# A change to a kernel

A Trainium2 kernel in raw Bass. Each change is traced through the code before it is run; then its result is given, and at the end why.

## The inputs

From the reference program:

~~~python
kernel_name = 'mk_xattn_seq_d1_seqx_r8_9db978'
~~~

The reference program's inputs, by name, type and shape:

~~~text
x: float32 [8, 56, 256]
ctx_2048: float32 [8, 1500, 256]
L0_xattn_ln1_scale: float32 [256]
L0_xattn_ln1_offset: float32 [256]
L0_xattn_wq1: float32 [256, 2048]
L0_xattn_bq1: float32 [2048]
L0_xattn_wk1: float32 [256, 2048]
L0_xattn_bk1: float32 [2048]
L0_xattn_wv1: float32 [256, 2048]
L0_xattn_bv1: float32 [2048]
L0_xattn_wo1: float32 [2048, 256]
L0_xattn_bo1: float32 [256]
L0_xattn_bias_k1: float32 [1, 1, 16, 128]
L0_xattn_bias_v1: float32 [1, 1, 16, 128]
L0_xattn_ln2_scale: float32 [256]
L0_xattn_ln2_offset: float32 [256]
L0_xattn_wq2: float32 [256, 2048]
L0_xattn_bq2: float32 [2048]
L0_xattn_wk2: float32 [256, 2048]
L0_xattn_bk2: float32 [2048]
L0_xattn_wv2: float32 [256, 2048]
L0_xattn_bv2: float32 [2048]
L0_xattn_wo2: float32 [2048, 256]
L0_xattn_bo2: float32 [256]
L0_xattn_bias_k2: float32 [1, 1, 16, 128]
L0_xattn_bias_v2: float32 [1, 1, 16, 128]
L0_xattn_ln_mlp_scale: float32 [256]
L0_xattn_ln_mlp_offset: float32 [256]
L0_xattn_w_fc1: float32 [256, 1024]
L0_xattn_b_fc1: float32 [1024]
L0_xattn_w_fc2: float32 [1024, 256]
L0_xattn_b_fc2: float32 [256]
~~~

## The kernel

This version passes the check below. Parts that the changes do not touch are left out, as marked.

~~~python
import concourse.bass as bass
from concourse import mybir
from contextlib import ExitStack
F32 = mybir.dt.float32
F32R = mybir.dt.float32r
ALU = mybir.AluOpType
ACT = mybir.ActivationFunctionType
X = mybir.AxisListType.X
ds = bass.ds
LAYERS, B, Q, D, H, K, T, F = 2, 8, 56, 256, 16, 128, 1500, 1024
P = 128
DC = D // P
ROWS = B * Q
RG = 4
RGP = ROWS // RG
FLAT = Q * H
TILES = FLAT // P
TQ = P // H
# ... lines 19 to 28 left out
GT = (4, 3)
# ... lines 30 to 32 left out
SUB_LAG, PV_LAG = 14, 17
FIRST_SUMS = {17: (), 18: (), 19: (0, 1), 20: (2, 3)}
AHEAD = 2
FIRST_WIDE = 18
# ... lines 37 to 43 stand in the diff
TURNED = GROUPS - 1
TURN_STEP = 7
NAT_W = 2 * D + 2
FT = F // P
QUADS = H // 4
JOBS = 2 * H
SCALE = float(K) ** -0.5
LN_EPS = 1e-5
HI, LO = 0, 1
TERMS = ((HI, HI), (HI, LO), (LO, HI))
COL_LN = 0
COL_BQ = COL_LN + 3 * 2 * DC
COL_BV = COL_BQ + LAYERS * H
COL_B1 = COL_BV + LAYERS * H
N_COLS = COL_B1 + FT
INIT = 4
LN_CHAIN = 5
EXTRA = 80
LAST_HEAD = (H - 1) * TQ
# ... lines 63 to 65 left out
def build(nc, x_rows, ctx_nat, ctx_tr, weights, cols, out_bias, head_rows, value_rows,
          ident_in, mask_in, pick_in, dk_rows, lb_flat, out):
    stack = ExitStack()
    with stack:
        place_at = [(nc.sbuf_base + 63) // 64 * 64]
        def sb(name, shape, dtype):
            size = 4
            for n in shape[1:]:
                size *= n
            at = place_at[0]
            place_at[0] += (size + 31) // 32 * 32
            return nc.alloc_sbuf_tensor_at(name, shape, dtype, offset=at)
        def sem(name):
            return stack.enter_context(nc.semaphore(name))
# ... lines 80 to 85 left out
        filler = sb("filler", [P, P], F32)
# ... lines 87 to 90 left out
        mx_part = sb("mx_part", [P, BLOCKS, GT[0] * BLOCKS], F32)
        mx_all = sb("mx_all", [P, GT[0] * BLOCKS], F32)
        g_cols = sb("g_cols", [P, DC, H], F32)
        g_parts = sb("g_parts", [P, 2, DC, H], F32R)
        cq = sb("cq", [H, LAYERS], F32)
        dv = sb("dv", [EXTRA, LAYERS, K], F32)
        mask = sb("mask", [EXTRA, H], F32)
        pick = sb("pick", [P, TQ, EXTRA], F32)
# ... lines 99 to 105 stand in the diff
        ln_r = sb("ln_r", [RGP, RG], F32)
        ln_b = sb("ln_b", [RGP, RG], F32)
        p80 = sb("p80", [EXTRA, ROWS], F32R)
        at_turn = place_at[0]
# ... lines 110 to 116 stand in the diff
        slots = [sb("slots0", [XT, NCT, GT[0] * P], F32)]
        at_slots1 = place_at[0]
        slots.append(sb("slots1", [XT, NCT, GT[1] * P], F32))
        at_qs = place_at[0]
        qs = [sb("qs0", [P, 2, DC, GT[0] * P], F32R)]
        at_qs1 = place_at[0]
        qs.append(sb("qs1", [P, 2, DC, GT[1] * P], F32R))
        at_max = place_at[0]
        t_max = [sb(f"t_max{h}", [P, GT[h] * P], F32) for h in range(HALVES)]
# ... lines 126 to 162 left out
        psum = stack.enter_context(nc.psum_tensor("psum", [P, 8 * BANK], F32))
        bank = [psum[:, i * BANK:(i + 1) * BANK] for i in range(8)]
# ... lines 165 to 173 left out
        QP_BANK = [[bank[5], bank[6]], [bank[7], bank[2]]]
        C_BANK = [bank[0], bank[1], bank[7], bank[2]]
        Y_BANK = [bank[3], bank[4], bank[6], bank[5]]
        zeroed, filled = sem("zeroed"), sem("filled")
        x_in = [sem(f"x_in{g}") for g in range(RG)]
        tables_in, consts_in, bo_in = sem("tables_in"), sem("consts_in"), sem("bo_in")
        setup_step = sem("setup_step")
        cq_step, cq_ready, dv_ready = sem("cq_step"), sem("cq_ready"), sem("dv_ready")
        nat_in, tr_in = sem("nat_in"), sem("tr_in")
        nat_hi, nat_lo, tr_hi, tr_lo = sem("nat_hi"), sem("nat_lo"), sem("tr_hi"), sem("tr_lo")
        w_in = [sem(f"w_in{u}") for u in range(4)]
        w_hi, w_lo, w_used = sem("w_hi"), sem("w_lo"), sem("w_used")
        hrow_in, vrow_in = sem("hrow_in"), sem("vrow_in")
# ... lines 187 to 193 stand in the diff
        qp_mm, qp_out = sem("qp_mm"), sem("qp_out")
        lb_mm, lb_rows_ready, lb_written = sem("lb_mm"), sem("lb_rows_ready"), sem("lb_written")
        slot_row_in = [sem(f"slot_row_in{h}") for h in range(HALVES)]
        max_row_in = [sem(f"max_row_in{h}") for h in range(HALVES)]
        qs_hi, qs_lo = sem("qs_hi"), sem("qs_lo")
        first_qs_hi, first_qs_lo = sem("first_qs_hi"), sem("first_qs_lo")
        most_qs_hi = sem("most_qs_hi")
        s_mm, copied, max_done = sem("s_mm"), sem("copied"), sem("max_done")
# ... lines 202 to 204 left out
        sub_done, exp_hi, exp_done = sem("sub_done"), sem("exp_hi"), sem("exp_done")
        pt_lo, pv_mm = sem("pt_lo"), sem("pv_mm")
        rden_ready, pn_ready = sem("rden_ready"), sem("pn_ready")
        on_act, on_dve = sem("on_act"), sem("on_dve")
        ot_mm, ot_out, ot_last = sem("ot_mm"), sem("ot_out"), sem("ot_last")
        turned, moved = sem("turned"), sem("moved")
        pn_picked = sem("pn_picked")
        dv80_step, p80_hi, p80_lo = sem("dv80_step"), sem("p80_hi"), sem("p80_lo")
        dvm_ready, oth_early, oth_hi, oth_lo = sem("dvm_ready"), sem("oth_early"), sem("oth_hi"), sem("oth_lo")
        oth_used = sem("oth_used")
        c_mm, c_hi, c_lo, g32_ready = sem("c_mm"), sem("c_hi"), sem("c_lo"), sem("g32_ready")
        y_mm, xb_ready, saved, x_ready = sem("y_mm"), sem("xb_ready"), sem("saved"), sem("x_ready")
        out_written = sem("out_written")
        settled = sem("settled")
        N_TABLES, N_CONSTS = 2, 2
        def settle(eng):
# ... lines 221 to 233 stand in the diff
                eng.sem_inc(counter, INIT)
        qt_tiles = qt[:].rearrange("p n c r -> p c n r")
        def head_rows_of(h):
            return qt[:].rearrange("p n c (h e) -> p c n h e", h=H, e=TQ)[:, :, :, ds(h, 1)].rearrange(
# ... lines 238 to 240 left out
        def by_tile(ap):
            return ap.rearrange("p c (n e) -> p c n e", e=TQ)
# ... lines 243 to 253 left out
        def as_f32(ap):
            return ap.bitcast(F32)
# ... lines 256 to 265 left out
        def scores(h, k, first=False):
# ... lines 267 to 272 left out
        def last_head(ap):
            return ap.rearrange("p c (n r) -> p c n r", r=P)[:, :, :, LAST_HEAD:P]
# ... lines 275 to 284 left out
        def _(sp):
# ... lines 286 to 304 left out
            def load_nat(batch, n, p):
                sp.wait_ge(nat_lo, INIT + n)
                settle(sp)
                sp.dma_start(nat_stage[:], ctx_nat[ds(batch, 1), ds(p, 1)].rearrange(
                    "a b t c d -> (a b t) c d")).then_inc(nat_in, 16)
            def load_tr(batch, n, p):
                sp.wait_ge(tr_lo, INIT + n)
# ... lines 312 to 321 left out
            sp.wait_ge(zeroed, INIT + 1)
# ... lines 323 to 328 left out
            for l in range(LAYERS):
# ... lines 330 to 334 left out
                for quad in range(QUADS - 1):
                    for u in range(4):
                        load_weight(l * JOBS + quad * 4 + (u + 4), u, l * H + quad * 4 + (u + 1))
                        head = quad * 4 + u
                        if l == 0 and head == 1:
                            load_nat(0, 0, 0)
                        if l == 0 and head - 4 in TR_HEADS[:2]:
                            load_tr(0, TR_HEADS.index(head - 4) + 1, TR_HEADS.index(head - 4) + 1)
                    if quad + 1 < QUADS - 1:
                        load_dk_rest(l, quad + 1)
# ... lines 345 to 351 stand in the diff
                    if not first:
                        sp.wait_ge(mt_turned, INIT + l * GROUPS + b * 2 + (h - 1))
                        settle(sp)
                    sp.dma_start(t_max[h][CT:XT, :], extra_row(b, h)).then_inc(max_row_in[h], 16)
                    if not first:
                        sp.wait_ge(pt_lo, INIT + l * LAYER_STEPS + b * STEPS + (h * NCT - STEPS + 1))
                        settle(sp)
# ... lines 359 to 372 left out
                def batch_loads(b, first, last):
# ... lines 374 to 395 left out
                    if not last:
                        load_nat(batch_at(l, b + 1), nat + PIECES, 0)
                        load_tr(batch_at(l, b + 1), tr + 3, 3)
                sp.wait_ge(lb_rows_ready, INIT + l + 1)
                sp.dma_start(lb_flat[l:l + 1, :].rearrange("a (n h e) -> (a h) n e", h=H, e=TQ),
                             lb_rows[:].rearrange("h (n e) -> h n e", e=TQ)).then_inc(lb_written, 16)
                sp.wait_ge(lb_written, l * 16 + 16)
# ... lines 403 to 408 stand in the diff
                    sp.dma_start(mask[:], mask_in).then_inc(consts_in, 16)
                    sp.dma_start(pick[:], pick_in).then_inc(consts_in, 16)
                batch_loads(0, True, False)
# ... lines 412 to 414 left out
                sp.wait_ge(pt_lo, INIT + l * LAYER_STEPS + (LAYER_STEPS - NCT))
                settle(sp)
# ... lines 417 to 433 left out
        def _(pool):
            def weight_lo(job, u):
                pool.wait_ge(w_hi, INIT + job + 1)
                settle(pool)
                nc.gpsimd.tensor_tensor(w[u][:, LO, :], w_raw[u][:], as_f32(w[u][:, HI, :]),
                                        ALU.subtract).then_inc(w_lo, 1)
            def nat_part_lo(n, p):
# ... lines 441 to 444 left out
                nc.gpsimd.tensor_tensor(lo_part, nat_stage[:], as_f32(hi_part), ALU.subtract).then_inc(nat_lo, 1)
            def tr_part_lo(n, p):
                hi_part, lo_part = piece_views(p)[2:]
                pool.wait_ge(tr_hi, INIT + n + 1)
                settle(pool)
                nc.gpsimd.tensor_tensor(lo_part, tr_stage[:], as_f32(hi_part), ALU.subtract).then_inc(tr_lo, 1)
            def split_q(b, h, half, n):
                src = qt_tiles[:, half, ds(b * TILES + h * GT[0], GT[h])]
                nc.gpsimd.tensor_copy(of_tiles(qs[h][:, HI, half]), src).then_inc(qs_hi, 1)
                pool.wait_ge(qs_hi, INIT + n + 1)
# ... lines 455 to 463 stand in the diff
            nc.gpsimd.memset(nat[96:P, 0, :], 0.0).then_inc(setup_step, 1)
            pool.wait_ge(setup_step, INIT + 2)
            settle(pool)
            nc.gpsimd.memset(nat[:, :, D:D + 2], 1.0).then_inc(setup_step, 1)
            pool.wait_ge(setup_step, INIT + 3)
            settle(pool)
# ... lines 470 to 475 stand in the diff
                weight_lo(u, u)
            pool.wait_ge(h_lo, INIT + DC)
            for u in range(2, 4):
                weight_lo(u, u)
            for l in range(LAYERS):
# ... lines 481 to 492 left out
                def weights_lo(b, i, h, c):
                    pool.wait_ge(exp_done, INIT + l * LAYER_STEPS + b * STEPS + (i + 1))
                    settle(pool)
                    nc.gpsimd.tensor_tensor(split_weights(h, LO, c), logits(h, c),
                                            as_f32(split_weights(h, HI, c)), ALU.subtract).then_inc(pt_lo, 1)
                def batch_steps(b, first, last):
                    pieces = l * KEPT + b * PIECES
                    for k in range(STEPS):
                        i, h, c = lagging(k, SUB_LAG)
                        if i >= 0 or not first:
                            weights_lo(b, i, h, c)
                        if k in SPLIT_SECOND:
                            half = SPLIT_SECOND.index(k)
                            if half == 0:
                                pool.wait_ge(s_mm, INIT + l * LAYER_STEPS + b * STEPS + 1)
# ... lines 508 to 514 stand in the diff
                            nat_part_lo(pieces + p, p)
                        if k in TR_STEPS and not last:
                            p = TR_STEPS.index(k)
                            tr_part_lo(pieces + PIECES + p, p)
                        if k + STEPS in TR_STEPS and not first:
                            p = TR_STEPS.index(k + STEPS)
# ... lines 521 to 534 left out
                pool.wait_ge(pt_lo, INIT + (l + 1) * LAYER_STEPS)
# ... lines 536 to 538 left out
                nc.gpsimd.tensor_copy(dv80[:], dv_l).then_inc(dv80_step, 1)
                pool.wait_ge(dv80_step, INIT + l * 2 + 1)
                settle(pool)
                nc.gpsimd.tensor_tensor(dv80[32:64], dv_l[32:64], as_f32(dv80[32:64]),
                                        ALU.subtract).then_inc(dv80_step, 1)
                pool.wait_ge(dv80_step, INIT + l * 2 + 2)
                def mask_values(h, u):
                    nc.gpsimd.tensor_tensor(dvm[u][:], as_f32(dv80[:]), mask[:, ds(h, 1)].to_broadcast([EXTRA, K]),
                                            ALU.mult).then_inc(dvm_ready, 1)
# ... lines 548 to 551 left out
                weight_lo(l * JOBS + (H + 1), 1)
                pool.wait_ge(oth_lo, INIT + l * H + 2)
                for u in range(2, 4):
                    weight_lo(l * JOBS + (H + u), u)
                with pool.Fori(0, QUADS - 1) as quad:
                    for u in range(4):
                        weight_lo(l * JOBS + quad * 4 + (H + 4 + u), u)
                        pool.wait_ge(c_mm, INIT + l * H + quad * 4 + (u + 1))
                        settle(pool)
# ... lines 561 to 566 stand in the diff
                    weight_lo((l + 1) * JOBS + u, u)
            for u in range(4):
                weight_lo(LAYERS * JOBS + 4 + u, u)
        @block.tensor
        def _(pe):
            mm = nc.tensor.matmul
            def keep_busy(n):
                for _ in range(n):
                    mm(IDLE_BANK[:, 0:P], filler[:], filler[:], start=True, stop=True)
            def norm_transposes(m):
                for g in range(RG):
                    pe.wait_ge(xn_act if g % 2 else xn_dve, INIT + m * (RG // 2) + g // 2 + 1)
# ... lines 579 to 584 left out
            def first_blocks(m, job, banks, done):
# ... lines 586 to 588 left out
                pe.wait_ge(w_hi, INIT + job + 2)
                for c in range(DC):
                    pe.wait_ge(h_hi, INIT + m * DC + c + 1)
                    for u in range(2):
                        term(u, HI, HI, c)
                for u in range(2):
                    pe.wait_ge(w_lo, INIT + job + u + 1)
# ... lines 596 to 607 left out
            def project(out_bank, u, job, moving, ready, more):
                pe.wait_ge(w_hi, INIT + job + 1)
                for a, m in TERMS:
                    if (a, m) == (LO, HI):
                        pe.wait_ge(w_lo, INIT + job + 1)
# ... lines 613 to 619 left out
            def queries(u, n, job):
                pe.wait_ge(q_lo, INIT + n - 3)
                project(Q_BANK[u][:, 0:ROWS], u, job, lambda m, c: ht[:, m, c, :], None, False).then_inc(q_mm, 1)
            def carried_queries(u, n):
# ... lines 624 to 627 left out
                pe.wait_ge(qp_out, INIT + 2 * (n - 1))
                pe.wait_ge(q_hi, INIT + n + 1)
                for c in range(DC):
                    for a in (HI, LO):
                        term(a, HI, c)
                pe.wait_ge(q_lo, INIT + n + 1)
                for c in range(DC):
                    term(HI, LO, c).then_inc(qp_mm if c == 0 else w_used, 1)
            def score_chunk(h, c, k, first, first_of=None):
                R = GT[h] * P
                terms = [(half, a, m) for half in range(DC) for a, m in TERMS]
                if first_of is not None:
# ... lines 640 to 646 stand in the diff
            def context_of_high(h, c, j, out_bank):
                hi = split_weights(h, HI, c)[:, j * P:(j + 1) * P]
                mm(out_bank[:, 0:D + 2], hi, ctx_nat_hi(c), start=(c == 0), stop=False, skip_group_check=True)
                mm(out_bank[:, 0:D], hi, ctx_nat_lo(c), start=False, stop=False, skip_group_check=True)
            def context_of_low(h, c, j, out_bank):
                lo = split_weights(h, LO, c)[:, j * P:(j + 1) * P]
# ... lines 653 to 661 left out
            def head_context(u, n, job, extra):
                s = u % 2
                pe.wait_ge(c_lo, INIT + n - 3)
                if extra:
                    project(C_BANK[u][:, 0:ROWS], u, job, lambda m, c: oth[s][:, m, c, :],
                            ((oth_hi, INIT + n + 1), (oth_lo, INIT + n + 1)), True).then_inc(oth_used, 1)
                    pe.wait_ge(dvm_ready, INIT + n + 1)
                    mm(C_BANK[u][:, 0:ROWS], dvm[u][:], p80[:], start=False, stop=True).then_inc(c_mm, 1)
                else:
                    project(C_BANK[u][:, 0:ROWS], u, job, lambda m, c: ht[:, m, c, :], None, False).then_inc(c_mm, 1)
            def first_contexts(n, job):
# ... lines 673 to 677 left out
                for u in range(2):
                    pe.wait_ge(dvm_ready, INIT + n + u + 1)
                    mm(C_BANK[u][:, 0:ROWS], dvm[u][:], p80[:], start=False, stop=True).then_inc(c_mm, 1)
# ... lines 681 to 720 left out
            for l in range(LAYERS):
# ... lines 722 to 737 left out
                pe.wait_ge(saved, INIT + l * RG)
# ... lines 739 to 743 left out
                def group_contexts(b, i, h, c, out_banks, tail_exp):
                    if h == 0 and c % PCT == 0:
                        pe.wait_ge(nat_lo, INIT + l * KEPT + b * PIECES + (i // STEPS) * PIECES + c // PCT + 1)
                    order = (3, 0, 1, 2) if h == 0 else range(GT[h])
                    if tail_exp is not None:
                        pe.wait_ge(exp_hi, INIT + l * SUB_LAG + tail_exp + 1)
                    else:
                        pe.wait_ge(pt_lo, INIT + l * LAYER_STEPS + b * STEPS + (i + 1))
                    for j in order:
                        if c == 0 and j == 3:
                            pe.wait_ge(on_dve, INIT + l * (3 * B) + b * 3 + (i // STEPS) * 3 - 1)
                        elif c == 0 and out_banks is O_LAST and j < 2:
                            pe.wait_ge(copied, INIT + (l + 1) * LAYER_STEPS)
                        elif c == 0 and out_banks is O_LAST:
                            pe.wait_ge(on_act, INIT + (l + 1) * (2 * GROUPS) - 3)
                        elif c == 0 and j in (0, 2):
                            pe.wait_ge(on_act, INIT + l * (2 * GROUPS) + b * 4 + (i // NCT) * 2 + j // 2 - 1)
# ... lines 761 to 765 left out
                    if tail_exp is not None:
                        pe.wait_ge(pt_lo, INIT + l * LAYER_STEPS + b * STEPS + (i + 1))
# ... lines 768 to 770 left out
                def batch_steps(b, first, tail):
                    for k in range(PV_LAG if tail else STEPS):
                        h, c = divmod(k, NCT)
                        before = (b - 1 if h == 0 else b, 1 - h)
                        group = l * GROUPS + b * 2 + h
                        if not tail:
                            banks = len(FIRST_BANKS) if first and k < FIRST_WIDE else len(S_BANK)
                            if not (first and k < banks):
                                pe.wait_ge(copied, INIT + l * LAYER_STEPS + b * STEPS + (k + 1 - banks))
                            if c == 0 and not (first and h == 0):
                                pe.wait_ge(qs_lo, INIT + l * (2 * GROUPS - 2) + b * 4 + 2 * h)
                            if h == 0 and c % PCT == 0:
                                pe.wait_ge(tr_lo, INIT + l * KEPT + b * PIECES + c // PCT + 1)
# ... lines 784 to 793 left out
                pe.wait_ge(on_act, INIT + (l + 1) * (2 * GROUPS) - 2)
                pe.wait_ge(on_dve, INIT + (l + 1) * (3 * B) - 1)
                residual(l)
                pe.wait_ge(on_act, INIT + (l + 1) * (2 * GROUPS) - 1)
                pe.wait_ge(on_dve, INIT + (l + 1) * (3 * B))
                context_transposes(0, 2, OT_BANK)
                pe.wait_ge(on_act, INIT + (l + 1) * (2 * GROUPS))
# ... lines 801 to 817 left out
            pe.wait_ge(c_lo, INIT + LAYERS * H - 2)
            first_blocks(LAYERS, LAYERS * JOBS, C_BANK, c_mm)
            output_quad(LAYERS * H, LAYERS * JOBS, False, True, False)
            output_quad(LAYERS * H + 4, LAYERS * JOBS + 4, False, False, True)
        @block.scalar
        def _(act):
            go = nc.scalar.activation
            def weight_hi(job, u, n_raw):
# ... lines 826 to 834 stand in the diff
                    go(xn[:, g, :], Y_BANK[g][0:RGP, 0:D] if m else xres[:, g, :], ACT.Identity,
                       bias=ln_b[:, g:g + 1], scale=ln_r[:, g:g + 1]).then_inc(xn_act, 1)
            def norm(m):
                at = m * (2 * DC) + COL_LN
                act.wait_ge(xt_mm, INIT + m * DC + DC)
                go(ht[:, HI, 0, :], LN_BANK[0][:, 0:ROWS], ACT.Identity, bias=col[:, ds(at + DC, 1)],
                   scale=col[:, ds(at, 1)]).then_inc(h_hi, 1)
                act.wait_ge(h32_ready, INIT + m * DC + 1)
                go(ht[:, HI, 1, :], ht32[:, 1, :], ACT.Copy).then_inc(h_hi, 1)
            for g in range(2, RG):
                act.dma_start(xres[:, g], x_rows[:, g]).then_inc(x_in[g], 16)
# ... lines 846 to 861 stand in the diff
                first_at = batch_at(l, 0) * TILES
                def query_hi(u, h):
# ... lines 864 to 869 stand in the diff
                        if not (last_quad and u == 3):
                            query_hi((u + 1) % 4, quad * 4 + (u + 1))
                        if u == 0:
                            weight_hi(l * JOBS + quad * 4 + 3, 3, l * 8 + quad)
                        elif not last_quad:
                            weight_hi(l * JOBS + quad * 4 + (u + 3), u - 1, l * 8 + quad + 1)
                        if last_quad and u == 3:
                            act.wait_ge(qp_out, INIT + l * (2 * H) + 2 * (H - 1))
                            act.wait_ge(gp_used, INIT + (l + 1) * H)
                            for half in range(DC):
# ... lines 880 to 898 stand in the diff
                    rounded = go(split_weights(h, HI, c), logits(h, c), ACT.Exp)
                    if tail:
                        rounded.then_inc(exp_hi, 1)
                    go(logits(h, c), logits(h, c), ACT.Exp).then_inc(exp_done, 1)
                def normalized(b, h, out_banks):
                    act.wait_ge(rden_ready, INIT + l * GROUPS + b * 2 + (h + 1))
                    act.wait_ge(turned, INIT + l * TURNED + b * 2 + h)
                    for j in range(0, GT[h], 2):
                        go(on[:, j], out_banks[j][:, 0:D + 2], ACT.Copy,
                           scale=rden[:, ds(batch_at(l, b) * TILES + (h * GT[0] + j), 1)]).then_inc(on_act, 1)
                def copy_first(n):
# ... lines 910 to 916 left out
                    go(slot(h, c), scores(h, n, True), ACT.Copy).then_inc(copied, 1)
                def batch_steps(b, first, tail):
                    for k in range(PV_LAG if tail else STEPS):
# ... lines 920 to 933 left out
                        if not first and not tail:
# ... lines 935 to 938 left out
                            go(slot(h, c), scores(h, k), ACT.Copy).then_inc(copied, 1)
# ... lines 940 to 947 left out
                for s in range(2):
                    go(by_tile(oth[s][:, HI])[:, :, early], head_rows_of(s)[:, :, early],
                       ACT.Copy).then_inc(oth_early, 1)
# ... lines 951 to 955 left out
                go(qt_tiles[:, :, last_at - GT[1]:last_at - 1],
                   OT_BANK[:, 0:DC * 2 * P].rearrange("p (c n r) -> p c n r", c=DC, r=P), ACT.Copy).then_inc(ot_out, 1)
                act.wait_ge(ot_out, INIT + l + 1)
                act.wait_ge(ot_last, INIT + l + 1)
                act.wait_ge(moved, INIT + (l + 1) * (TURNED * MOVES * 16))
                for s in range(2):
                    go(by_tile(oth[s][:, HI])[:, :, late], head_rows_of(s)[:, :, late],
                       ACT.Copy).then_inc(oth_hi, 1)
                act.wait_ge(pn_picked, INIT + l + 1)
                go(p80[:].rearrange("p (t e) -> p t e", e=TQ), PICK_BANK[0:EXTRA, 0:ROWS].rearrange(
                    "p (e t) -> p t e", e=TQ), ACT.Copy).then_inc(p80_hi, 1)
                def context_hi(h, s, free):
                    act.wait_ge(oth_used, INIT + free)
                    go(by_tile(oth[s][:, HI]), head_rows_of(h), ACT.Copy).then_inc(oth_hi, 1)
                def head_context(u, h):
                    act.wait_ge(c_mm, INIT + l * H + h + 1)
                    go(cs[u][:, HI, :], C_BANK[u][:, 0:ROWS], ACT.Identity,
                       bias=col[:, ds(l * H + h + COL_BV, 1)]).then_inc(c_hi, 1)
# ... lines 974 to 976 left out
                def output_quad(quad, first_quad, last_quad):
                    for u in range(4):
                        if first_quad and u == 0:
                            weight_hi(l * JOBS + (H + 4), 0, l * 8 + 5)
                        if not (last_quad and u >= 2):
# ... lines 982 to 999 stand in the diff
                    go(xres[:, g, :], Y_BANK[g][0:RGP, 0:D], ACT.Copy).then_inc(saved, 1)
            def gelu(f):
                n = LAYERS * H + f
                act.wait_ge(c_mm, INIT + n + 1)
                act.wait_ge(c_lo, INIT + n - 1)
                go(g32[f % 2][:], C_BANK[f % 4][:, 0:ROWS], ACT.Gelu,
                   bias=col[:, COL_B1 + f:COL_B1 + f + 1]).then_inc(g32_ready, 1)
                act.wait_ge(g32_ready, INIT + f + 1)
                go(cs[f % 4][:, HI, :], g32[f % 2][:], ACT.Copy).then_inc(c_hi, 1)
# ... lines 1009 to 1013 left out
        def _(dve):
            V = nc.vector
            def rows_of(m, g):
                return Y_BANK[g][0:RGP, 0:D] if m else xres[:, g, :]
            def statistics(m, g):
                V.bn_stats(ln_stat[:, g, :], rows_of(m, g)).then_inc(ln_stats, 1)
            def aggregate(m, g):
                dve.wait_ge(ln_stats, INIT + m * RG + g + 1)
                V.bn_aggr(ln_mv[:, g, :], ln_stat[:, g, :]).then_inc(ln_aggr, 1)
            def norm(m, while_waiting):
# ... lines 1024 to 1031 stand in the diff
                dve.wait_ge(ln_chain, INIT + base + 3)
                V.scalar_tensor_tensor(ln_r[:], ln_u[:], 1.5, ln_y[:], ALU.add, ALU.mult).then_inc(ln_chain, 1)
                dve.wait_ge(ln_chain, INIT + base + 4)
                V.scalar_tensor_tensor(ln_b[:], ln_mv[:, :, 0], -1.0, ln_r[:], ALU.mult, ALU.mult).then_inc(ln_chain, 1)
# ... lines 1036 to 1042 stand in the diff
                    dve.wait_ge(xt_mm, INIT + m * DC + DC)
                    if c == 0:
                        dve.wait_ge(h_hi, INIT + m * DC + 1)
                    at = m * (2 * DC) + (COL_LN + c)
                    V.tensor_scalar(ht32[:, c, :], LN_BANK[c][:, 0:ROWS], col[:, ds(at, 1)], col[:, ds(at + DC, 1)],
                                    ALU.mult, ALU.add).then_inc(h32_ready, 1)
                dve.wait_ge(h32_ready, INIT + m * DC + DC)
                for c in range(DC):
                    dve.wait_ge(h_hi, INIT + m * DC + c + 1)
                    V.tensor_tensor(ht[:, LO, c, :], ht32[:, c, :], as_f32(ht[:, HI, c, :]),
                                    ALU.subtract).then_inc(h_lo, 1)
            def add_bias(m):
                dve.wait_ge(bo_in, m * 16 + 16)
                dve.wait_ge(saved, INIT + m * RG)
# ... lines 1057 to 1066 left out
            def rows_complete(n, jobs, g):
                if g < RG - 1:
                    dve.wait_ge(y_mm, INIT + n * (RG - 1) + g + 1)
                else:
                    dve.wait_ge(w_used, INIT + jobs)
# ... lines 1072 to 1078 left out
            def output_sum():
                dve.wait_ge(xb_ready, INIT + LAYERS * RG + RG)
                for g in range(RG):
                    rows_complete(LAYERS, LAYERS * JOBS + FT, g)
                    V.tensor_tensor(xres[:, g, :], Y_BANK[g][0:RGP, 0:D], xres[:, g, :], ALU.add).then_inc(x_ready, 1)
            def key_bias_product(m, h, u, n_raw, first):
# ... lines 1085 to 1087 left out
                V.tensor_tensor(g_prod[s][:], w_raw[u][:, 0:DC * K].rearrange("p (c k) -> p c k", c=DC),
                                dk.rearrange("p (a k) -> p a k", a=1).to_broadcast([P, DC, K]),
                                ALU.mult).then_inc(gp_ready, 1)
                dve.wait_ge(gp_ready, INIT + m * H + h + 1)
                V.tensor_reduce(g_cols[:, :, ds(h, 1)], g_prod[s][:], X, ALU.add).then_inc(gp_used, 1)
            def bias_differences():
                dve.wait_ge(hrow_in, 16)
                V.tensor_tensor(hdiff[:], hrow[:, 0], hrow[:, 1], ALU.subtract).then_inc(dk_ready, 1)
                dve.wait_ge(dk_ready, INIT + 1)
                V.tensor_tensor(hprod[:], hdiff[:], hrow[:, 2], ALU.mult).then_inc(cq_step, 1)
                dve.wait_ge(cq_step, INIT + 1)
                V.tensor_reduce(cq[:], hprod[:], X, ALU.add).then_inc(cq_ready, 1)
            def value_difference():
                dve.wait_ge(vrow_in, 3 * 16)
                V.tensor_tensor(dv[:], vrow[:, 0], vrow[:, 1], ALU.subtract).then_inc(dv_ready, 1)
            V.memset(filler[:], 0.0).then_inc(filled, 1)
# ... lines 1104 to 1108 left out
            norm(0, bias_differences)
            value_difference()
            for l in range(LAYERS):
                first_at = batch_at(l, 0) * TILES
                def query_lo(u, h):
                    dve.wait_ge(q_hi, INIT + l * H + h + 1)
                    V.scalar_tensor_tensor(qh[u][:, LO, :], Q_BANK[u][:, 0:ROWS], col[:, ds(l * H + h + COL_BQ, 1)],
                                           as_f32(qh[u][:, HI, :]), ALU.add, ALU.subtract).then_inc(q_lo, 1)
# ... lines 1117 to 1129 stand in the diff
                            key_bias_product(l, quad * 4 + (u + 2), (u + 2) % 4, l * 8 + quad + (u + 2) // 4, False)
                        if l == 0 and h in TR_HEADS:
                            tr_part_hi(TR_HEADS.index(h), TR_HEADS.index(h))
                        if l == 0 and h in NAT_HEADS:
                            nat_part_hi(NAT_HEADS.index(h), NAT_HEADS.index(h))
# ... lines 1135 to 1142 left out
                else:
                    query_lo(0, 0)
                    query_lo(1, 1)
                    query_quad(0, True, False)
                    with dve.Fori(1, QUADS - 1) as quad:
                        query_quad(quad, False, False)
                    query_quad(QUADS - 1, False, True)
                for half in range(DC):
# ... lines 1151 to 1159 stand in the diff
                dve.wait_ge(rows_set, INIT + (l + 1) * HALVES)
                dve.wait_ge(cq_ready, INIT + 1)
                V.tensor_scalar(lb_rows[:], LB_BANK[0:H, 0:ROWS], cq[:, ds(l, 1)], SCALE,
                                ALU.add, ALU.mult).then_inc(lb_rows_ready, 1)
                def shifted(b, i, h, c):
                    if c == 0:
                        dve.wait_ge(copied, INIT + l * LAYER_STEPS + b * STEPS + (i + NCT))
                        dve.wait_ge(slot_row_in[h], (l * B + b) * 16 + (i // STEPS + 1) * 16)
                        dve.wait_ge(shift_ready, INIT + l * GROUPS + b * 2 + (i // NCT + 1))
                    V.tensor_tensor(logits(h, c), logits(h, c), shift(h, c), ALU.subtract).then_inc(sub_done, 1)
                def chunk_max(b, k, h, c, first):
                    done = (l * GROUPS + b * 2 + h) * (NCT - 1)
                    from_copy = first and k != NCT - 1
                    if from_copy:
                        dve.wait_ge(copied, INIT + l * LAYER_STEPS + (k + 1))
                    else:
                        dve.wait_ge(s_mm, INIT + l * LAYER_STEPS + b * STEPS + (k + 1))
                    if c == 1:
                        dve.wait_ge(copied, INIT + l * LAYER_STEPS + b * STEPS + k)
# ... lines 1179 to 1213 left out
                def normalized(b, h, out_banks):
# ... lines 1215 to 1222 left out
                    for j in range(1, n, 2):
                        V.tensor_scalar(on[:, j], out_banks[j][:, 0:D + 2], rden[:, ds(batch_at(l, b) * TILES + (h * GT[0] + j), 1)],
                                        None, ALU.mult).then_inc(on_dve, 1)
                def extra_weights(b, h):
                    dve.wait_ge(on_act, INIT + l * (2 * GROUPS) + b * 4 + (2 * h + 2))
                    dve.wait_ge(on_dve, INIT + l * (3 * B) + b * 3 + (2 + h))
                    V.tensor_copy(pn_extra[:, tiles_of(batch_at(l, b), h)], on[:, 0:GT[h], D + 1]).then_inc(pn_ready, 1)
                def turn_context(b, h):
                    extra_weights(b, h)
                    dve.wait_ge(moved, INIT + (l * TURNED + b * 2 + h) * (MOVES * 16))
                    V.transpose(turn[:, 0:GT[h]], on[:, 0:GT[h], 0:D]).then_inc(turned, 1)
                def batch_steps(b, first, last, tail):
                    pieces = l * KEPT + b * PIECES
                    scored = INIT + l * LAYER_STEPS + b * STEPS
                    for k in range(PV_LAG if tail else STEPS):
# ... lines 1238 to 1252 left out
                        if c == 0 and ended:
                            turned_max(*ended)
                            gathered_max(*ended)
# ... lines 1256 to 1262 stand in the diff
                            dve.wait_ge(pv_mm, scored - STEPS + NCT + PCT * (p + 1))
                            nat_part_hi(pieces + p, p)
                        if k in TR_STEPS and not last:
                            p = TR_STEPS.index(k)
                            tr_part_hi(pieces + PIECES + p, p)
                        if k + STEPS in TR_STEPS and not first and not tail:
                            p = TR_STEPS.index(k + STEPS)
# ... lines 1270 to 1290 left out
                for s in range(2):
                    dve.wait_ge(oth_hi, INIT + l * H + s + 1)
                    V.tensor_tensor(by_tile(oth[s][:, LO])[:, :, late], head_rows_of(s)[:, :, late],
                                    by_tile(as_f32(oth[s][:, HI]))[:, :, late], ALU.subtract).then_inc(oth_lo, 1)
                def context_lo(h, s):
                    dve.wait_ge(oth_hi, INIT + l * H + h + 1)
                    V.tensor_tensor(by_tile(oth[s][:, LO]), head_rows_of(h), by_tile(as_f32(oth[s][:, HI])),
                                    ALU.subtract).then_inc(oth_lo, 1)
                def head_context(u, h):
                    dve.wait_ge(c_hi, INIT + l * H + h + 1)
                    V.scalar_tensor_tensor(cs[u][:, LO, :], C_BANK[u][:, 0:ROWS], col[:, ds(l * H + h + COL_BV, 1)],
                                           as_f32(cs[u][:, HI, :]), ALU.add, ALU.subtract).then_inc(c_lo, 1)
                dve.wait_ge(p80_hi, INIT + l + 1)
                p80_l = p80[64:EXTRA].rearrange("p (t e) -> p t e", e=TQ)
                V.tensor_tensor(p80_l, PICK_BANK[64:EXTRA, 0:ROWS].rearrange("p (e t) -> p t e", e=TQ),
                                as_f32(p80_l), ALU.subtract).then_inc(p80_lo, 1)
# ... lines 1307 to 1384 left out
~~~

## The check

Each version is built for the chip and then run in the instruction-level simulator with its race detector on. The run must end, and the outputs must be finite and agree with the reference within bounds. A version can fail by a data race, a semaphore race, a deadlock, NaN or inf, wrong values, a read of memory that it has not written, or a refusal by the build. The simulator fills memory that was never written with NaN and refuses most reads of bytes that still belong to an earlier tile.

## Change 1, to the kernel above

~~~diff
--- before.py
+++ after.py
@@ -37,7 +37,7 @@
 RING = 4
 NAT_STEPS = (9, 13, 17, 21)
 TR_STEPS = (18, 22, 26, 30)
-TR_HEADS, NAT_HEADS, FIRST_NAT = (2, 5, 9, 12), (7, 13), {2: 3, 3: 9}
+TR_HEADS, NAT_HEADS, FIRST_NAT = (2, 5, 9, 12), (7,), {1: 1, 2: 7, 3: 16}
 SPLIT_NEXT, SPLIT_SECOND = (12, 15), (0, 4)
 QUARTER, QUARTERS = 32, 4
 MOVES = QUARTERS * QUARTERS
@@ -99,7 +99,7 @@
         ln_stat = sb("ln_stat", [RGP, RG, 6], F32)
         ln_mv = sb("ln_mv", [RGP, RG, 2], F32)
         ln_v = sb("ln_v", [RGP, RG], F32)
-        eps = sb("eps", [RGP, 1], F32)
+        minus_half = sb("minus_half", [RGP, RG], F32)
         ln_y = sb("ln_y", [RGP, RG], F32)
         ln_t = sb("ln_t", [RGP, RG], F32)
         ln_u = sb("ln_u", [RGP, RG], F32)
@@ -110,7 +110,7 @@
         dk_first = sb("dk_first", [P, 4 * K], F32)
         g_prod = [sb(f"g_prod{s}", [P, DC, K], F32) for s in range(2)]
         assert place_at[0] - at_turn == GT[0] * D * 4
-        act_ready = sb("act_ready", [RGP, 1], F32)
+        act_ready = sb("act_ready", [P, 1], F32)
         N_TR, N_NAT = DC * 2 * T, NCT * NAT_W
         ctx = sb("ctx", [P, N_TR + N_NAT], F32R)
         at_slots0 = place_at[0]
@@ -187,7 +187,7 @@
         dk_ready, dk_written = sem("dk_ready"), sem("dk_written")
         dk_first_in, dk_rest_in = sem("dk_first_in"), sem("dk_rest_in")
         gp_ready, gp_used, g_split = sem("gp_ready"), sem("gp_used"), sem("g_split")
-        ln_stats, ln_aggr, ln_chain, ln_root = sem("ln_stats"), sem("ln_aggr"), sem("ln_chain"), sem("ln_root")
+        ln_stats, ln_aggr, ln_chain, ln_pow = sem("ln_stats"), sem("ln_aggr"), sem("ln_chain"), sem("ln_pow")
         xn_dve, xn_act, xt_mm = sem("xn_dve"), sem("xn_act"), sem("xt_mm")
         h32_ready, h_hi, h_lo = sem("h32_ready"), sem("h_hi"), sem("h_lo")
         q_mm, q_hi, q_lo = sem("q_mm"), sem("q_hi"), sem("q_lo")
@@ -221,13 +221,13 @@
             eng.sem_inc(settled, 1)
         started_by = {
             "pe": [w_used, xt_mm, q_mm, qp_mm, lb_mm, s_mm, pv_mm, ot_mm, pn_picked, oth_used, c_mm, y_mm],
-            "act": [saved, ln_root, xn_act, w_hi, h_hi, q_hi, qp_out, most_qs_hi, first_qs_hi, copied, exp_hi, exp_done, on_act, ot_out,
+            "act": [saved, xn_act, w_hi, h_hi, q_hi, qp_out, most_qs_hi, first_qs_hi, copied, exp_hi, exp_done, on_act, ot_out,
                     p80_hi, oth_early, oth_hi, c_hi, g32_ready],
             "dve": [filled, x_ready, ln_stats, ln_aggr, ln_chain, xn_dve, h32_ready, h_lo, dk_ready, cq_step, cq_ready,
                     dv_ready, gp_ready, gp_used, g_split, q_lo, first_qs_lo, lb_rows_ready, nat_hi, tr_hi, max_done,
                     mt_turned, mt_reduced, mt_gathered, max_spread, shift_ready, rows_set, sub_done, rden_ready, pn_ready, on_dve, ot_last, turned, moved, p80_lo,
                     oth_lo, c_lo, xb_ready],
-            "pool": [zeroed, setup_step, nat_lo, tr_lo, w_lo, qs_hi, qs_lo, pt_lo, dv80_step, dvm_ready],
+            "pool": [zeroed, setup_step, nat_lo, tr_lo, w_lo, ln_pow, qs_hi, qs_lo, pt_lo, dv80_step, dvm_ready],
         }
         def start(eng, name):
             for counter in started_by[name]:
@@ -345,7 +345,6 @@
                 if l == 0:
                     load_nat(0, 1, 1)
                     load_tr(0, PIECES - 1, PIECES - 1)
-                    load_nat(0, 2, 2)
                 def extra_row(b, h):
                     return lb_flat[l:l + 1, ds(batch_at(l, b) * FLAT + h * GT[0] * P, GT[h] * P)]
                 def load_extra(b, h, first):
@@ -403,6 +402,7 @@
                 for h in range(HALVES):
                     load_extra(0, h, True)
                 if l == 0:
+                    load_nat(0, 2, 2)
                     load_nat(0, 3, 3)
                 load_bias(l)
                 if l == 0:
@@ -455,9 +455,13 @@
                 settle(pool)
                 nc.gpsimd.tensor_tensor(of_tiles(qs[h][:, LO, half]), src, of_tiles(as_f32(qs[h][:, HI, half])),
                                         ALU.subtract).then_inc(qs_lo, 1)
+            def norm(m):
+                pool.wait_ge(ln_chain, INIT + m * LN_CHAIN + 1)
+                settle(pool)
+                nc.gpsimd.tensor_tensor(ln_y[:], ln_v[:], minus_half[:], ALU.pow).then_inc(ln_pow, 1)
             start(pool, "pool")
             nc.gpsimd.memset(vrow[:], 0.0).then_inc(zeroed, 1)
-            nc.gpsimd.memset(eps[:], LN_EPS).then_inc(setup_step, 1)
+            nc.gpsimd.memset(minus_half[:], -0.5).then_inc(setup_step, 1)
             nat = as_f32(ctx[:, N_TR:N_TR + N_NAT]).rearrange("p (t d) -> p t d", t=NCT)
             pool.wait_ge(setup_step, INIT + 1)
             settle(pool)
@@ -470,6 +474,7 @@
             nc.gpsimd.memset(nat[0:CT, :, D + 1], 0.0).then_inc(setup_step, 1)
             pool.wait_ge(setup_step, INIT + 4)
             settle(pool)
+            norm(0)
             pool.wait_ge(xn_dve, INIT + RG // 2)
             pool.wait_ge(xn_act, INIT + RG // 2)
             for u in range(2):
@@ -508,7 +513,7 @@
                                 settle(pool)
                             split_q(batch_at(l, b), 1, half, l * (2 * GROUPS - 2) + b * 4 + half)
                         if l == 0 and first and k in FIRST_NAT.values():
-                            p = 2 + list(FIRST_NAT.values()).index(k)
+                            p = 1 + list(FIRST_NAT.values()).index(k)
                             nat_part_lo(p, p)
                         if k in NAT_STEPS and not first:
                             p = NAT_STEPS.index(k)
@@ -561,6 +566,7 @@
                         mask_values(quad * 4 + (u + 4), u)
                 for u in range(2):
                     weight_lo((l + 1) * JOBS + u, u)
+                norm(l + 1)
                 pool.wait_ge(xn_dve, INIT + (l + 2) * (RG // 2))
                 pool.wait_ge(xn_act, INIT + (l + 2) * (RG // 2))
                 for u in range(2, 4):
@@ -640,7 +646,7 @@
                     terms = [(half, a, m) for m in (HI, LO) for half in range(DC) for a in (HI, LO)[:2 - m]]
                 for half, a, m in terms:
                     if first_of is not None and (half, a) == (0, HI):
-                        pe.wait_ge(first_qs_lo if m else first_qs_hi, INIT + first_of + 1)
+                        pe.wait_ge(first_qs_lo if m else first_qs_hi, INIT + (first_of + 1) * DC)
                     last = mm(scores(h, k, first), ctx_tr_chunk(half, a, c), qs[h][:, m, half, 0:R],
                               start=(half, a, m) == terms[0], stop=(half, a, m) == terms[-1])
                 last.then_inc(s_mm, 1)
@@ -826,9 +832,6 @@
                 act.wait_ge(w_in[u], n_raw * 16 + 16)
                 act.wait_ge(w_used, INIT + job - 3)
                 go(w[u][:, HI, :], w_raw[u][:], ACT.Copy).then_inc(w_hi, 1)
-            def root(m):
-                act.wait_ge(ln_aggr, INIT + m * RG + RG)
-                go(ln_y[:], ln_mv[:, :, 1], ACT.Abs_reciprocal_sqrt, bias=eps[:]).then_inc(ln_root, 1)
             def norm_rows(m):
                 act.wait_ge(ln_chain, INIT + m * LN_CHAIN + LN_CHAIN)
                 for g in range(1, RG, 2):
@@ -846,16 +849,13 @@
             for u in range(2):
                 act.dma_start(w_raw[u][:], weights[u]).then_inc(w_in[u], 16)
             start(act, "act")
-            act.wait_ge(setup_step, INIT + 1)
-            settle(act)
-            go(act_ready[:], eps[:], ACT.Abs_reciprocal_sqrt)
-            root(0)
+            act.wait_ge(filled, INIT + 1)
+            go(act_ready[:], filler[:, 0:1], ACT.Copy)
             for u in range(3):
                 act.wait_ge(w_in[u], 16)
                 go(w[u][:, HI, :], w_raw[u][:], ACT.Copy).then_inc(w_hi, 1)
-                if u == 0:
+                if u == 1:
                     norm_rows(0)
-                if u == 1:
                     act.wait_ge(tables_in, 16 * N_TABLES)
                     norm(0)
             for l in range(LAYERS):
@@ -864,6 +864,8 @@
                     act.wait_ge(q_mm, INIT + l * H + h + 1)
                     go(qh[u][:, HI, :], Q_BANK[u][:, 0:ROWS], ACT.Identity,
                        bias=col[:, ds(l * H + h + COL_BQ, 1)]).then_inc(q_hi, 1)
+                def last_query(u, c):
+                    return QP_BANK[u % 2][c][:, 0:ROWS].rearrange("p (n e) -> p n e", e=TQ)[:, first_at:first_at + GT[0]]
                 def query_quad(quad, last_quad):
                     for u in range(4):
                         h = quad * 4 + u
@@ -880,19 +882,21 @@
                                 go(most_heads(qs[0][:, HI, half]), qt_tiles[:, half, first_at:first_at + GT[0], 0:LAST_HEAD],
                                    ACT.Copy).then_inc(most_qs_hi, 1)
                         act.wait_ge(qp_mm, INIT + l * H + h + 1)
+                        if last_quad and u == 3:
+                            for c in range(DC):
+                                if c == 1:
+                                    act.wait_ge(w_used, INIT + l * JOBS + h + 1)
+                                go(last_head(qs[0][:, HI])[:, c], last_query(u, c), ACT.Copy, scale=SCALE).then_inc(first_qs_hi, 1)
+                            act.wait_ge(first_qs_lo, INIT + (l + 1) * DC)
                         for c in range(DC):
                             if c == 1:
                                 act.wait_ge(w_used, INIT + l * JOBS + h + 1)
                             go(head_rows_of(h)[:, c], QP_BANK[u % 2][c][:, 0:ROWS].rearrange("p (n e) -> p n e", e=TQ),
                                ACT.Copy, scale=SCALE).then_inc(qp_out, 1)
-                        if last_quad and u == 1:
-                            go(act_ready[:], eps[:], ACT.Exp)
                 query_hi(0, 0)
                 with act.Fori(0, QUADS - 1) as quad:
                     query_quad(quad, False)
                 query_quad(QUADS - 1, True)
-                act.wait_ge(qp_out, INIT + (l + 1) * (2 * H))
-                go(last_head(qs[0][:, HI]), qt_tiles[:, :, first_at:first_at + GT[0], LAST_HEAD:P], ACT.Copy).then_inc(first_qs_hi, 1)
                 def weights_hi(b, i, h, c, tail=False):
                     act.wait_ge(sub_done, INIT + l * LAYER_STEPS + b * STEPS + (i + 1))
                     act.wait_ge(pv_mm, INIT + l * LAYER_STEPS + b * STEPS + (i + 1 - RING))
@@ -982,18 +986,13 @@
                             head_context((u + 2) % 4, quad * 4 + (u + 2))
                         if not last_quad:
                             context_hi(quad * 4 + (u + 4), u % 2, l * H + quad * 4 + (u + 3))
-                        if not (first_quad and u == 0) and not (last_quad and u == 3):
+                        if not (first_quad and u == 0) and not (last_quad and u == 3 and l + 1 < LAYERS):
                             weight_hi(l * JOBS + quad * 4 + (H + 4 + u), u, l * 8 + quad + 5)
-                        if last_quad and u == 1:
-                            go(act_ready[:], eps[:], ACT.Abs_reciprocal_sqrt)
                 output_quad(0, True, False)
                 with act.Fori(1, QUADS - 1) as quad:
                     output_quad(quad, False, False)
                 output_quad(QUADS - 1, False, True)
-                root(l + 1)
                 norm_rows(l + 1)
-                if l + 1 == LAYERS:
-                    weight_hi(LAYERS * JOBS + 3, 3, LAYERS * 8)
                 norm(l + 1)
                 act.wait_ge(xn_dve, INIT + (l + 2) * (RG // 2))
                 for g in range(RG):
@@ -1024,8 +1023,8 @@
                 base = m * LN_CHAIN
                 dve.wait_ge(ln_aggr, INIT + m * RG + RG)
                 V.tensor_scalar(ln_v[:], ln_mv[:, :, 1], LN_EPS, None, ALU.add).then_inc(ln_chain, 1)
-                dve.wait_ge(ln_chain, INIT + base + 1)
-                dve.wait_ge(ln_root, INIT + m + 1)
+                while_waiting()
+                dve.wait_ge(ln_pow, INIT + m + 1)
                 V.scalar_tensor_tensor(ln_t[:], ln_v[:], -0.5, ln_y[:], ALU.mult, ALU.mult).then_inc(ln_chain, 1)
                 dve.wait_ge(ln_chain, INIT + base + 2)
                 V.tensor_tensor(ln_u[:], ln_t[:], ln_y[:], ALU.mult).then_inc(ln_chain, 1)
@@ -1036,7 +1035,6 @@
                 for g in range(0, RG, 2):
                     V.tensor_scalar(xn[:, g, :], rows_of(m, g), ln_mv[:, g, 0:1], ln_r[:, g:g + 1],
                                     ALU.subtract, ALU.mult).then_inc(xn_dve, 1)
-                while_waiting()
                 if m == 0:
                     dve.wait_ge(tables_in, 16 * N_TABLES)
                 for c in (1, 0):
@@ -1117,13 +1115,13 @@
                 def query_quad(quad, first_quad, last_quad):
                     for u in range(4):
                         h = quad * 4 + u
+                        if not (last_quad and u == 3) and not (first_quad and u == 0):
+                            query_lo((u + 1) % 4, quad * 4 + (u + 1))
                         if last_quad and u == 2:
                             dve.wait_ge(gp_used, INIT + (l + 1) * H)
                             V.tensor_copy(g_parts[:, HI], g_cols[:]).then_inc(g_split, 1)
                             dve.wait_ge(g_split, INIT + 2 * l + 1)
                             V.tensor_tensor(g_parts[:, LO], g_cols[:], as_f32(g_parts[:, HI]), ALU.subtract).then_inc(g_split, 1)
-                        if not (last_quad and u == 3) and not (first_quad and u == 0):
-                            query_lo((u + 1) % 4, quad * 4 + (u + 1))
                         if u == 2 and not last_quad:
                             dve.wait_ge(dk_rest_in, quad * 16 + (l * (QUADS - 1) + 1) * 16)
                         if not (first_quad and u < 2) and not (last_quad and u >= 2):
@@ -1151,9 +1149,11 @@
                     dve.wait_ge(most_qs_hi, INIT + l * DC + half + 1)
                     V.tensor_tensor(most_heads(qs[0][:, LO, half]), qt_tiles[:, half, first_at:first_at + GT[0], 0:LAST_HEAD],
                                     most_heads(as_f32(qs[0][:, HI, half])), ALU.subtract)
-                dve.wait_ge(first_qs_hi, INIT + l + 1)
-                V.tensor_tensor(last_head(qs[0][:, LO]), qt_tiles[:, :, first_at:first_at + GT[0], LAST_HEAD:P],
-                                last_head(as_f32(qs[0][:, HI])), ALU.subtract).then_inc(first_qs_lo, 1)
+                for c in range(DC):
+                    dve.wait_ge(first_qs_hi, INIT + l * DC + c + 1)
+                    V.scalar_tensor_tensor(last_head(qs[0][:, LO])[:, c], QP_BANK[1][c][:, 0:ROWS].rearrange(
+                        "p (n e) -> p n e", e=TQ)[:, first_at:first_at + GT[0]], SCALE, last_head(as_f32(qs[0][:, HI]))[:, c],
+                        ALU.mult, ALU.subtract).then_inc(first_qs_lo, 1)
                 dve.wait_ge(lb_mm, INIT + l + 1)
                 for h in range(HALVES):
                     V.memset(t_max[h][P - BLOCK:P], LOWEST).then_inc(rows_set, 1)
@@ -1256,7 +1256,7 @@
                         if c == 1 and ended and not first:
                             spread_max(*ended)
                         if l == 0 and first and k in FIRST_NAT.values():
-                            p = 2 + list(FIRST_NAT.values()).index(k)
+                            p = 1 + list(FIRST_NAT.values()).index(k)
                             nat_part_hi(p, p)
                         if k in NAT_STEPS and not first and not tail:
                             p = NAT_STEPS.index(k)
~~~

### Trace

1. The hunks in order.
- Constants: `NAT_HEADS` becomes `(7,)` and `FIRST_NAT` becomes `{1: 1, 2: 7, 3: 16}` (nat pieces, `nat_stage`).
- `eps` [RGP,1] becomes `minus_half` [RGP,RG]; `act_ready` becomes [P,1].
- Semaphore `ln_root` (ACT) becomes `ln_pow` (Pool).
- SP: `load_nat(0, 2, 2)` moves behind `load_extra`.
- Pool: `norm(m)` is new, writing `ln_y` by `ALU.pow`; it is called after setup and after each layer's weights. The nat piece index is now `1 +`.
- PE: the first-query wait is `(first_of + 1) * DC`.
- ACT: `root` is gone; the warm-up reads `filler`; `norm_rows(0)` comes after weight 1. The last head's part of `qs[0]` HI comes straight from `QP_BANK[1]`, before the qt writes. Weight job 67 is rounded earlier.
- DVE: `while_waiting()` is earlier; the wait on `ln_chain` base+1 is replaced by one on `ln_pow`; `query_lo` precedes the `g_parts` split; the last head's LO comes from PSUM in two halves; nat index `1 +`.

2. Space. `sb` rounds to 32 bytes: `eps` took 4→32, `minus_half` takes 16→32, and `act_ready` stays at 32. No address moves, and the assert over `at_turn` is untouched.

3. Nat pieces. Head 7 gives p=0. FIRST_NAT values 1, 7, 16 give p = 1, 2, 3 on both DVE and Pool. SP `load_nat(0,1,1)` needs `nat_lo` INIT+1, from head 7. Piece 2 needs INIT+2, from Pool step 1. Piece 3 needs INIT+3, from Pool step 7. Would SP stall something that step 1 needs? Left where it was, load 2 would have blocked the extra rows; now it follows `load_extra(0, h, True)`. PE consumes in the first batch from step 19 (`FIRST_SUMS`), behind `nat_lo`. No cycle appears in the printed lines.

4. Norm chain, m=0. DVE writes `ln_v` with `ln_chain` → INIT+1. Pool waits for that, reads `ln_v` and `minus_half`, and increments `ln_pow` → INIT+1. DVE waits `ln_pow` INIT+1 and then reads `ln_v` and `ln_y`. The dropped wait on base+1 is covered through Pool. `minus_half` is written under `setup_step` INIT+1, which Pool has waited for. For m=1 Pool waits INIT+6; five chain increments came before it, the fourth being the last reader of `ln_y`, so the overwrite is ordered. `ln_pow` starts at INIT in the Pool list. Operands are SBUF f32 [112,4]. The Trainium skill does not say whether `pow` is accepted there; nothing printed refuses it. (v+eps)^-0.5 is the value wanted.

5. Could Pool's `norm(l + 1)` block its producer? It comes after `weight_lo` of jobs (l+1)*32 and +1, whose `w_hi` ACT gives in the last output quad at u=0 and u=1. DVE's statistics need only PE sums. It closes. `bias_differences` needs `hrow_in`; its load is left out, and nothing printed ties it to the norm.

6. ACT start. `filled` INIT+1 comes from the DVE memset of `filler` over [P,P], so `filler[:, 0:1]` is written before it is read. `norm_rows(0)` after weights 0 and 1 delays only. Pool waits on `xn_act` before needing `w_hi`, and weights 0 and 1 are already rounded.

7. Job 67: l=1, quad=3, u=3 gives 32+12+20+3 = 67, n_raw 8+3+5 = 16 = `LAYERS * 8`. It waits for `w_used` INIT+64. Job 63 needs ACT's `c_hi` of head 15, issued at u=1 of that quad, so there is no cycle. For l=0 the `l + 1 < LAYERS` term keeps the old skip.

8. New direct query, last quad, u=3, h=15. Shapes: `last_head(...)[:, c]` is [128,4,8]; `last_query` is [128,56,8] cut to four tiles, the same. ACT reads bank 7 (c=0) and increments `first_qs_hi`; DVE reads bank 7 while ACT reads bank 2. DVE reads bank 2 only after the second increment. ACT then waits `first_qs_lo` INIT+(l+1)*DC before reading both again. ACT and DVE never share a bank, as the Trainium skill's PSUM page requires of different engines on one bank and quadrant. DVE takes one PSUM input, and QP*SCALE − HI is the right low part. DVE reaches this without needing the held-back `qp_out`, since `most_qs_hi` comes earlier, so the pair does not deadlock.

9. What did the old `first_qs_hi` carry? The removed lines were `act.wait_ge(qp_out, INIT + (l + 1) * (2 * H))` and then the copy with `.then_inc(first_qs_hi, 1)`. Anyone behind `first_qs_hi` was therefore also behind every write of `qt`, head 15 included. Now ACT's order is HI c=0, HI c=1, wait `first_qs_lo`, and only then `go(head_rows_of(h)[:, c], ...)` with `qp_out` reaching INIT+31 and INIT+32 in layer 0. Both `first_qs` counts are complete before those writes start.

10. Who reads head 15 in `qt` behind that chain? Pool, layer 0, b=0, k=0: `SPLIT_SECOND.index(0)` = 0, `pool.wait_ge(s_mm, INIT + l * LAYER_STEPS + b * STEPS + 1)`, settle, then `split_q(batch_at(l, b), 1, 0, ...)`. Its source is `qt_tiles[:, half, ds(b * TILES + h * GT[0], GT[h])]`, three tiles at all 128 columns, including 120..127. ACT writes those columns for all 56 tiles in the head 15 copy. Is the read ordered after that write? `s_mm` INIT+1 follows chunk 0, which waits `first_qs_hi` and `first_qs_lo` at INIT+2. Neither implies `qp_out` INIT+31. `split_q` has no `qp_out` wait of its own, and `weights_lo` is skipped since i < 0 with `first`. The second half at k=4 waits for no `qp_out` either. From the printed lines, write and read are unordered: a race on `qt` in SBUF.

11. The same loss touches PSUM. Chunks of the first batch use `FIRST_BANKS` with no `copied` wait while k is below its length. Once `first_qs_lo` is complete, PE goes on to chunk 1 while ACT reads banks 7 and 2 for `qt`. The bank order and PE lines 784 to 793 are left out, so whether a wait on `qp_out` stands there is not visible. If PE waited for it before chunk 0, `s_mm` would carry it and step 10 would close; but that wait was redundant before the change, and it would cancel the purpose of taking the queries from PSUM.

12. Other readers. DVE's `most_heads` reads columns 0..119 only, behind `most_qs_hi`, which follows `qp_out` through head 14. The DVE reorder of `query_lo` against the `g_parts` split waits on `q_hi` and `gp_used`, and neither needs the other.

13. Weighing. The norm, nat and weight changes close. The fault first met is in layer 0: Pool's `split_q` at k=0 reads head 15's columns of `qt` with nothing printed ordering it after ACT's write, as the removed `qp_out` wait did. A possible PE/ACT conflict on banks 7 and 2 has the same cause. The forecast is a data race; the doubt is an unseen `qp_out` wait on PE or Pool.

Verdict before the run: it fails with a data race (chance of passing: 36 in 100).

### Result

The version failed with a data race.

~~~text
PsumBankConflict: PSUM bank conflict (core 0): PE WRITE(psum) and the earlier Activation READ(psum) both use PSUM bank 2, partitions 0-31, and nothing orders them: the earlier instruction is Activation instruction #77 and engine PE is only synchronized with Activation instructions through #75.
Prior Instruction I-6552 : ACT Activation wait:S[w_used]>=20 out=[dt.float32@qt_49_set+248:[[14336, 128], [256, 56], [1, 8]]] in=[dt.float32@psum_set+1024:[[4096, 128], [1, 448]], 0, 0.08838834764831845, 0] func=ActivationFunctionType.Copy  update:S[qp_out]++1
Current Instruction I-2964 :  PE Matmult out=[dt.float32@psum_set+1024:[[4096, 125], [1, 512]]] in=[dt.float32r@qs0_84_set:[[2048, 128], [1, 512]], dt.float32r@ctx_81_set+250:[[12168, 128], [1, 125]]] start_tensor_calc=True stop_tensor_calc=False tile_size=(128, 128) tile_position=(0, 0) 
~~~

## Trying a fix

Steps 11 and 9 found it: `Activation instruction #77`, which raises `qp_out`, reads bank 2, while the PE Matmult (`ctx` +250, chunk 2) is ordered only through #75. PE needs all layer `qp_out` counts before chunk 1; step 10's Pool read of `qt` needs them too.

~~~diff
--- before.py
+++ after.py
@@ -510,4 +510,6 @@
                             half = SPLIT_SECOND.index(k)
                             if half == 0:
+                                if first:
+                                    pool.wait_ge(qp_out, INIT + (l + 1) * (2 * H))
                                 pool.wait_ge(s_mm, INIT + l * LAYER_STEPS + b * STEPS + 1)
                                 settle(pool)
@@ -782,4 +784,6 @@
                         if not tail:
                             banks = len(FIRST_BANKS) if first and k < FIRST_WIDE else len(S_BANK)
+                            if first and k == 1:
+                                pe.wait_ge(qp_out, INIT + (l + 1) * (2 * H))
                             if not (first and k < banks):
                                 pe.wait_ge(copied, INIT + l * LAYER_STEPS + b * STEPS + (k + 1 - banks))
~~~

`qp_out` gains 32 per layer, so the target is reached exactly by head 15's second copy. ACT reaches that copy after `first_qs_lo`, which needs no score chunk, so neither new wait closes a cycle. Chunk 0 stays early; its bank is likely neither 7 nor 2, since chunk 2 was the one reported. The remaining risk is a second fault in left-out lines, such as what `while_waiting` calls in later norms. Chance of passing: 77 in 100.

The patched version passed the check.

The pass confirms that the PE wait orders chunk 2 behind ACT's copies; the patched version was not run on a chip. The cause says "before chunk 1", but the reported write is chunk 2's, so waiting at `k == 1` likely orders one chunk too much. A wait at `k == 2` would likely do; the order of `FIRST_BANKS`, on which this rests, is left out. The PE wait was not run alone, so no run proves the need of the Pool wait.

## Why change 1 failed

The deciding rule is the message's bank rule: two engines may not use one bank and partitions unordered. The Trainium skill's PSUM page shares it. By that page a TensorE write against a ScalarE read of one bank and quadrant raises `PSUM_COLLISION` and mostly corrupts the read, so a chip is harmed when the two overlap. Before the change, `act.wait_ge(qp_out, INIT + (l + 1) * (2 * H))` ahead of the `first_qs_hi` increment protected these lines.

The trace in hindsight. The forecast of a data race was right. The reported pair is the one that step 11 held as only possible, while step 13 ranked another first. Step 9 decided it.

Step 13 is false in "The fault first met is in layer 0: Pool's `split_q` at k=0": the check stopped on PE's chunk 2 write to bank 2 against ACT's read.

Step 11 rested on left-out bank order and PE lines. The result settles that doubt: nothing ordered chunk 2 after ACT's read, and chunk 2 uses bank 2. A conflict on bank 7 was not reported.

Step 10's `qt` race was not reported either. The printed lines support it, though Pool's lines 481 to 492 are left out, and the patched version orders that read with its Pool wait, so no run shows whether the check would have stopped there.

To carry over. When a semaphore's increment is moved ahead of a wait it used to follow, list every consumer of that semaphore, and every instruction ordered only through such a consumer, and check what else it guarded. Here that was PSUM bank 2, which PE reuses, and, by the printed lines, the `qt` columns that Pool reads behind `s_mm`.
